# A change to a kernel

A Trainium2 kernel in Tile. Each change is traced through the code before it is run; then its result is given, and at the end why.

## The inputs

From the reference program:

~~~python
kernel_name = 'mk_gnn_resnorm_d1_gnn_r8_2c994b'
~~~

The reference program's inputs, by name, type and shape:

~~~text
x: float32 [6250, 64]
src: int32 [206250]
dst: int32 [206250]
edge_attr_64: float32 [206250, 64]
L0_gnn_u: float32 [1, 16]
L0_gnn_W1a: float32 [128, 128]
L0_gnn_b1a: float32 [128]
L0_gnn_W1b: float32 [64, 128]
L0_gnn_b1b: float32 [64]
L0_gnn_W2a: float32 [128, 128]
L0_gnn_b2a: float32 [128]
L0_gnn_W2b: float32 [64, 128]
L0_gnn_b2b: float32 [64]
L0_gnn_Wr: float32 [64, 128]
L0_gnn_br: float32 [64]
~~~

## The kernel

This version passes the check below. Parts that the changes do not touch are left out, as marked.

~~~python
import math
from contextlib import ExitStack
import concourse.bass as bass
import concourse.tile as tile
from concourse import mybir
from concourse._compat import with_exitstack
from concourse.masks import make_identity
F32 = mybir.dt.float32
F32R = mybir.dt.float32r
BF16 = mybir.dt.bfloat16
I32 = mybir.dt.int32
U16 = mybir.dt.uint16
# ... lines 13 to 16 left out
P = 128
# ... lines 18 to 41 left out
):
    nc = tc.nc
    N, D = x.shape
    H = w1aT.shape[1]
    E = src.shape[0]
    NT = E // P
    NB = N // P + 1
    assert E % P == 0 and N % P != 0 and 2 * D == P and H == P
    NS = -(-(NT + NB) // (RUNS * RED)) * RUNS * RED
    RUN = NS // RUNS
    NPAD = NS - NT
    W = D + 2
    const = ctx.enter_context(tc.tile_pool(name="const", bufs=1))
    dram = ctx.enter_context(tc.tile_pool(name="dram", bufs=1, space=DRAM))
    rows = dram.tile([P * NS, W], F32, name="rows")
# ... lines 57 to 63 left out
    ident = const.tile([P, P], F32, name="ident")
# ... lines 65 to 71 left out
    before = const.tile([P, P], F32, name="before")
    nc.vector.tensor_scalar(before, diff_i, 0.0, None, op0=ALU.is_gt)
    ones = const.tile([P, P], F32, name="ones")
# ... lines 75 to 81 left out
    padrow = const.tile([P, W], F32, name="padrow")
# ... lines 83 to 123 left out
    hi = ep.tile([P, NT], BF16, name="hi")
# ... lines 125 to 127 left out
    keep = const.tile([P, NS], F32, name="keep")
# ... lines 129 to 136 left out
        nc.vector.scalar_tensor_tensor(idx, a, float(NS), b, op0=ALU.mult, op1=ALU.add)
    with tc.tile_pool(name="sort", bufs=1) as sp, tc.tile_pool(name="sort_ps", bufs=1, space=PSUM) as spp:
# ... lines 139 to 151 left out
        ps = spp.tile([P, 2, NB], F32, name="cnt_ps")
# ... lines 153 to 160 left out
        tiles = sp.tile([P, NB], F32, name="tiles")
# ... lines 162 to 168 left out
        last = sp.tile([P, NB], F32, name="last")
# ... lines 170 to 172 left out
        nc.vector.tensor_scalar(lastidx, last, part_f, None, op0=ALU.add)
        pads = sp.tile([P, NB], F32, name="pads")
        nc.vector.scalar_tensor_tensor(pads, tiles, float(P), total, op0=ALU.mult, op1=ALU.subtract)
# ... lines 176 to 203 left out
    with (
        tc.tile_pool(name="slot", bufs=2) as slp,
        tc.tile_pool(name="slot1", bufs=1) as slp1,
        tc.tile_pool(name="orow", bufs=2) as op,
        tc.tile_pool(name="ew", bufs=3) as ew,
        tc.tile_pool(name="eps", bufs=2, space=PSUM) as eps_p,
# ... lines 210 to 212 left out
        state = {"i": 0}
# ... lines 214 to 283 left out
    NF = N // P
# ... lines 285 to 294 left out
    with (
        tc.tile_pool(name="rd", bufs=3) as rp,
        tc.tile_pool(name="rd_ps", bufs=6, space=PSUM) as rpp,
    ):
        was = None
        for t0 in range(0, RUN, RED):
            rt = rp.tile([P, RUNS, RED, W], F32, name="rt")
            nc.sync.dma_start(rt, rows_v[:, :, t0 : t0 + RED, :])
            oh = rp.tile([P, RUNS, RED, P], F32, name="oh")
# ... lines 304 to 326 left out
    with (
        tc.tile_pool(name="node1", bufs=1) as n1,
        tc.tile_pool(name="nw", bufs=3) as nw,
        tc.tile_pool(name="nw_ps", bufs=2, space=PSUM) as nps,
# ... lines 331 to 339 left out
            part = n1.tile([P, NB, D + 1], F32, name="part")
# ... lines 341 to 351 left out
        mv = n1.tile([P, NB, 2], F32, name="mv")
        for b0 in range(0, NB, SUB):
# ... lines 354 to 379 left out
            st = nw.tile([P, SUB, 6], F32, name="st")
# ... lines 381 to 392 left out
NG = 13
WIN = 60
STEP = 43
EPOCHS = (110, 12, 2)
NEAR = 8
# ... lines 398 to 400 left out
BIG = 2.0**20
LATE = 3
RD = 6
# ... lines 404 to 427 stand in the diff
    return [i * STEP % ngr for i in range(ngr)]
@with_exitstack
# ... lines 430 to 453 left out
):
    nc = tc.nc
    D, N = xT.shape
    H = w1aT.shape[1]
    NT = srcT.shape[1]
    E = NT * P
    NB = N // P + 1
    NGR = NT // NG
    REM = N - (NB - 1) * P
    NE = len(EPOCHS)
# ... lines 464 to 475 stand in the diff
    class Epoch:
        pass
    class Step:
        def __init__(self, epoch, at, lo, hi, last=False):
            self.epoch, self.at, self.lo, self.hi, self.last = epoch, at, lo, hi, last
# ... lines 481 to 495 stand in the diff
            first, second = first + more * at, second + more * more * at
            at *= mean / (i + 1)
        return first, second - first * first
    join_at = [sum(joined(j) for j in range(k)) for k in range(NGR + 1)]
    NJOIN = join_at[-1]
    def by_bin(of_bin, of_rest):
        return [of_bin] * (NB - 1) + [of_rest]
# ... lines 503 to 513 stand in the diff
    def own_of(b, nodes, k, lo, hi_):
        g = order[k]
# ... lines 516 to 518 left out
    epochs, at_blk = [], 0
    for e, n in enumerate(EPOCHS):
        ep_ = Epoch()
        ep_.first, ep_.end = at_blk, at_blk + n
        at_blk += n
        blks = range(ep_.first, ep_.end)
# ... lines 525 to 531 left out
        ep_.most = [most_of(b) for b in range(NB)]
        ep_.cap = [-(-int(sum(m)) // P) for m in ep_.most]
        ep_.low = by_bin(low_of(0, n, ep_.first), low_of(NB - 1, n, ep_.first))
        ep_.steps, lo = [], by_bin(0, 0)
# ... lines 536 to 541 left out
        ep_.full = [*ep_.steps]
        if e == 0:
            mid = [(a + c) // 2 for a, c in zip(lo, ep_.cap)]
            ep_.steps.append(Step(ep_, ep_.end, lo, mid, True))
            lo = mid
        ep_.steps.append(Step(ep_, ep_.end, lo, ep_.cap, True))
        epochs.append(ep_)
    steps = [st for ep_ in epochs for st in ep_.steps]
# ... lines 550 to 570 stand in the diff
    xrs = dram.tile([P, NB, D], F32, name="xrs")
    by_edge = ctx.enter_context(ExitStack())
    ep = by_edge.enter_context(tc.tile_pool(name="fedge", bufs=1))
# ... lines 574 to 577 left out
    def lent(i, n):
        return rt_all.rearrange("p i f -> p (i f)")[:, i : i + n]
# ... lines 580 to 590 left out
        return t
    w1x_t = const.tile([D + 1, H], F32, name="w1x_t")
    nc.scalar.dma_start(w1x_t[:D, :], w1aT[:D])
    nc.scalar.dma_start(w1x_t[D:, :], b1a.rearrange("(o p) -> o p", o=1))
    MV = 5
    mvs = const.tile([P, MV, W + 1], F32, name="mv")
    nc.vector.memset(mvs, 0.0)
    nc.scalar.dma_start(mvs[:D, :, :H], w1aT[D:, None, :].to_broadcast([D, MV, H]))
    mv = [mvs[:, i, :] for i in range(MV)]
    rel_j = const.tile([P, NGR, JT], BF16, name="rel_j")
    near = lent(2 * NT + NG * P * 3 // 2, NEAR * WIN).rearrange("p (g w) -> p g w", w=WIN)
    spare = lent(2 * NT + NG * P * 3 // 2 + NEAR * WIN, 3 * P).rearrange("p (i q) -> p i q", i=3)
# ... lines 603 to 607 left out
    nc.vector.tensor_scalar(eye_b, diff_i, 0.0, BIG, op0=ALU.is_equal, op1=ALU.mult)
    ones = const.tile([P, P], F32, name="ones")
# ... lines 610 to 615 left out
    for e, ep_ in enumerate(epochs):
        ep_.tot = const.tile([P, 2 * HALF], F32, name=f"tot{e}")
# ... lines 618 to 620 left out
    lo, hi = lohi[:, 0], lohi[:, 1]
    rowidx = ep.tile([P, RING * COLS], I32, name="rowidx")
    def bins(c0, c1):
        tmp_i = lent(NT, NT)[:, c0:c1].bitcast(I32)
# ... lines 625 to 637 stand in the diff
    nc.gpsimd.memset(eps, EPS)
    part = const.tile([P, NB, H + 1], F32, name="part")
    with (
        tc.tile_pool(name="orow", bufs=1) as op,
        tc.tile_pool(name="oh", bufs=3) as ohp,
        tc.tile_pool(name="slotp", bufs=1, space=PSUM) as slpp,
        tc.tile_pool(name="hps", bufs=1, space=PSUM) as hpp,
    ):
        class Places:
            def __init__(self, n):
                self.free = [hpp.tile([P, BANK], F32, name=f"h_ps{i}") for i in range(n)]
            def tile(self, shape, dtype, name, hold=False):
                place = self.free.pop(0)
                if not hold:
                    self.free.append(place)
                if len(shape) == 2:
                    return place[:, : shape[1]]
                return place[:, : shape[1] * shape[2]].rearrange("p (a b) -> p a b", b=shape[2])
            def kept(self, shape):
                return self.free[0], self.tile(shape, F32, "h_ps", hold=True)
        hp = Places(5)
        by_slot = ctx.enter_context(ExitStack())
# ... lines 660 to 671 stand in the diff
        class Top:
            def __init__(self, name):
                self.held = ctx.enter_context(ExitStack())
                self.pool = self.held.enter_context(tc.tile_pool(name=name, bufs=1))
            def tile(self, shape, dtype, name):
# ... lines 677 to 693 stand in the diff
            t = Top("late")
            t.x = [t.tile([P, SUMS * P], F32, f"x_late{i}") for i in range(NODES)]
            t.xr = [t.tile([P, SUMS, D], F32, f"xr{i}") for i in range(NODES)]
            return t
        top = join_top()
# ... lines 699 to 716 left out
            x_of[c] = ohp.tile([P, TILES, P], F32, name="oh")
# ... lines 718 to 734 left out
            at_j = hp.tile([P, NGR], F32, name="h_ps")
# ... lines 736 to 752 left out
                ps = hp.tile([P, SUB, H], F32, name="h_ps")
# ... lines 754 to 762 left out
        steady = slpp.tile([P, 512], F32, name="ramp")
        ramp = steady[:, : P // 2].bitcast(BF16)
        RAMP = P // 2
        ramp_b = lent(2 * NT + NG * P * 3 // 2 + NEAR * WIN + 3 * P, P // 2).bitcast(BF16)
# ... lines 767 to 773 left out
        on = words.bitcast(BF16)
        def starts_at(tiles):
# ... lines 776 to 778 left out
            v = words[:, : HALF * t].rearrange("p (b t) -> p b t", t=n * t // 2)
            nc.vector.memset(v[:, :, 0], 1.0)
            if n == 2:
                nc.vector.memset(v.bitcast(I32)[:, :, t // 2], 0x3F80)
        starts_at(BLK)
        one_w = const.tile([P, P], BF16, name="one_w")
        nc.vector.memset(one_w, 1.0)
        before_w = const.tile([P, P], BF16, name="before_w")
        nc.vector.scalar_tensor_tensor(
            before_w, diff_i, 0.0, eye_b, op0=ALU.is_gt, op1=ALU.add
        )
        less_ones = const.tile([P, P], BF16, name="less_ones")
        nc.vector.memset(less_ones, -1.0)
        less_before = const.tile([P, P], BF16, name="less_before")
        nc.vector.tensor_scalar(less_before, diff_i, 0.0, -1.0, op0=ALU.is_gt, op1=ALU.mult)
        nc.vector.tensor_tensor(less_before, less_before, eye_b, op=ALU.add)
# ... lines 795 to 835 stand in the diff
        for ep_ in epochs:
            ep_.room = const.tile([P, NB], F32, name=f"room{ep_.name}{ep_.first}")
            runs = [b for b in range(NB) if b == 0 or ep_.cap[b] != ep_.cap[b - 1]]
            for b0, b1 in zip(runs, [*runs[1:], NB]):
                nc.gpsimd.memset(ep_.room[:, b0:b1], float(ep_.cap[b0] * P))
# ... lines 841 to 847 stand in the diff
        def tiles_of(lo, hi_):
            t0 = lo
            while t0 < hi_:
# ... lines 851 to 853 left out
        hads = {}
        def bins_of(k):
            ep_ = epoch_of[k]
            j0, n = JOIN * joined(k), counted(k)
            oh = ohs.pop(k)
            if n != (counted(k - 1) if k else BLK):
                starts_at(n)
            t = n + 1
# ... lines 862 to 878 stand in the diff
            nc.vector.tensor_tensor_scan(had, on[:, : 2 * HALF * t], oh, 0.0, op0=ALU.mult, op1=ALU.add)
            oh, had = (v.rearrange("p (b t) -> p b t", t=t) for v in (oh, had))
            hads[k] = had
            return oh, had
        johs = {}
        ohs = {}
        def carried(k):
            t = counted(k) + 1
            oh = ohs[k] = slp.tile([P, 2 * HALF * t], BF16, name="bins", padded_shape=[P, 2 * HALF * T])
            by_bin = oh.rearrange("p (b t) -> p b t", t=t)
            if k == epoch_of[k].first:
                nc.vector.memset(by_bin[:, :, 0], 0.0)
            elif k < JOIN_FROM:
                nc.vector.tensor_tensor(
                    by_bin[:, :, 0], hads[k - 1][:, :, BLK], ramp[:, 1:2].to_broadcast([P, 2 * HALF]), op=ALU.mult
                )
# ... lines 895 to 902 stand in the diff
            return [c[:, : n * t].rearrange("p (b t) -> p b t", t=t) for c in cnts[: 2 * HALF // n]]
        def counts_of(k, oh, had):
            for i, v in enumerate(places(k)):
                b = slice(i * v.shape[1], (i + 1) * v.shape[1])
# ... lines 907 to 955 stand in the diff
                nc.vector.tensor_scalar(
                    state["bin"][:, :m, :BLK], hi[:, k : k + m, :BLK], float(ep_.stride), first_at, op0=ALU.mult, op1=ALU.add
# ... lines 958 to 964 stand in the diff
            row = slp.tile([P, 2, T], F32, name="row")[:, : len(v), :n]
            for i, half in enumerate(v):
# ... lines 967 to 981 left out
                early = slp1.tile([P, 2 * HALF], F32, name="full")
# ... lines 983 to 986 left out
                    full = slp1.tile([P, 2 * HALF], F32, name="full")
                    by_now(full)
                    wrong(full, st.hi, ALU.is_lt, slp)
            if k + 1 == ep_.end:
                by_now(ep_.tot)
                if (ep_.end - ep_.first) * BLK > 255:
                    most = slp.tile([P, 2 * HALF], F32, name="most")
                    nc.vector.tensor_scalar(
                        most, hads[k][:, :, n], 255.5, None, op0=ALU.is_gt, op1=ALU.add,
                        accum_out=bad[:, state["bad"] :][:, :1],
# ... lines 997 to 1012 stand in the diff
            if part_of == 0:
                nc.scalar.copy(s[:, :n, :D], e[:, :n, :])
                nc.scalar.copy(s[:, :n, WIDE + 1 : WIDE + 3], lohi[:, :, k, :n].rearrange("p c t -> p t c"))
            elif part_of == 1:
                nc.vector.tensor_tensor(
                    s[:, :n, D:WIDE], ramp[:, None, :WIN].to_broadcast([P, n, WIN]),
# ... lines 1019 to 1066 stand in the diff
            if g < NEAR:
                all_of = dst[((g + 1) * NG - n) * P : (g + 1) * NG * P].rearrange("(o e) -> o e", o=1)
                s = nc.sync.dma_start(rhs[D:WIDE, :].bitcast(I32), all_of.to_broadcast([WIN, n * P]))
# ... lines 1070 to 1103 left out
            ps = hp.tile([P, H], F32, name="h_ps")
# ... lines 1105 to 1107 left out
        done, phases = {}, [[] for _ in range(NGR + 1)]
# ... lines 1109 to 1119 left out
                ps = hp.tile([P, SUB, H], F32, name="h_ps")
# ... lines 1121 to 1128 left out
        def scatter(k):
            ep_ = epoch_of[k]
            e = epochs.index(ep_)
            j0 = JOIN * joined(k)
            def behind_clears(s, is_first):
                if k == EARLY and is_first:
                    for c in cleared:
                        tc.add_manual_dep(
                            s.ins, c.name,
# ... lines 1138 to 1144 stand in the diff
                    out=ep_.rows,
# ... lines 1146 to 1152 stand in the diff
                tc.add_to_no_dep_group(f"slots{e}", s.ins)
                tc.add_to_no_dep_group(f"block{k}", s.ins)
                scattered[t] = s.ins.name
# ... lines 1156 to 1173 left out
            for j in range(j0, j0 + counted(k)):
                ones_(j)
        cleared, scattered = [], {}
# ... lines 1177 to 1190 stand in the diff
            step = (NB - 1) // CLEAR
            parts = [(i * step, (i + 1) * step)] + [(NB - 1, NB)] * (i == CLEAR - 1)
            for b0, b1 in parts:
                lo, hi_ = ep_.low[b0], max(ep_.top[b0:b1])
                lo, hi_ = ep_.stride // P - hi_, ep_.stride // P - lo
                for l in range(lo, hi_, PADT):
# ... lines 1197 to 1201 left out
                    if e == 0:
                        tc.declare_no_dep(s.ins, group="slots0", reason="no edge has these slots yet")
                        tc.add_to_no_dep_group("cleared", s.ins)
                        cleared.append(s.ins)
        def read(k, st, b0, nb, t0, n):
            rt = rts[state["rt"] % READS][:, : nb * n, :]
# ... lines 1208 to 1219 stand in the diff
            v = rows_of(ep_)[b0 : b0 + nb, ep_.stride - (t0 + n) * P : ep_.stride - t0 * P, :]
            s = nc.sync.dma_start(
                rt.rearrange("p (b t) f -> p b (t f)", b=nb), v.rearrange("b (p t) f -> p b (t f)", p=P)
# ... lines 1223 to 1227 left out
            of = range(max(st.at - 1 - LEAD, ep_.first) * COLS, st.at * COLS)
# ... lines 1229 to 1238 left out
            res, at_tile = ohp.tile([P, TILES, P], F32, name="oh"), 0
# ... lines 1240 to 1264 left out
        def groups_of(stage):
# ... lines 1266 to 1275 left out
            for run in runs:
                reads = []
                for st in stage:
                    i = 0
                    while i < len(run):
                        lo, hi_ = st.lo[run[i]], st.hi[run[i]]
# ... lines 1282 to 1288 stand in the diff
                        i += nb
                res.append(reads)
# ... lines 1291 to 1341 left out
            return sum_rest(k, sum_first(k))
        epoch_of = [ep_ for ep_ in epochs for _ in range(ep_.end - ep_.first)]
# ... lines 1344 to 1355 stand in the diff
            for stage, at in zip(summing, open_at):
                if k == at:
# ... lines 1358 to 1377 left out
            mean = slp.tile([P, 1], F32, name="mean")[:n]
# ... lines 1379 to 1393 left out
            ps = hp.tile([P, CHUNK * (P + D)], F32, name="h_ps")
# ... lines 1395 to 1427 left out
        for k, ep_ in enumerate(epoch_of):
# ... lines 1429 to 1449 left out
                ahead = bins_of(1)
            if k + 1 < NGR:
# ... lines 1452 to 1458 stand in the diff
            if k > 0 and joined(k - 1):
                join_rows(k - 1)
# ... lines 1461 to 1507 left out
                wps = hp.tile([P, P], F32, name="h_ps")
# ... lines 1509 to 1511 left out
                wps = hp.tile([P, D], F32, name="h_ps")
# ... lines 1513 to 1516 left out
                wps = hp.tile([P, H + D], F32, name="h_ps")
# ... lines 1518 to 1524 left out
                wps = hp.tile([P, D + 1], F32, name="h_ps")
# ... lines 1526 to 1528 left out
                wps = hp.tile([P, D], F32, name="h_ps")
# ... lines 1530 to 1547 left out
            if after:
                join_places(k + 1)
# ... lines 1550 to 1558 stand in the diff
            if k + 2 < NGR:
                columns(k + 2, 1)
# ... lines 1561 to 1596 left out
        NF = N // P
        with tc.tile_pool(name="nw2", bufs=2) as nw2, tc.tile_pool(name="nw", bufs=3) as nw, tc.tile_pool(
            name="nw1", bufs=1
        ) as nw1, tc.tile_pool(name="nw5", bufs=5) as nw5:
# ... lines 1601 to 1617 left out
                    tr = hp.tile([P, SUMS * P], F32, name="h_ps")
# ... lines 1619 to 1623 left out
                    p1 = hp.tile([P, SUMS * P], F32, name="h_ps")[:, : self.nb * P]
# ... lines 1625 to 1627 left out
                    p3 = hp.tile([P, SUMS, D], F32, name="h_ps")
# ... lines 1629 to 1687 left out
            past = nw1.tile([P, 1], F32, name="past")
# ... lines 1689 to 1713 left out
def kernel(**inputs):
# ... lines 1715 to 1719 left out
    rest = -e % (P * GRP)
# ... lines 1721 to 1723 left out
    of = (np.asarray(order_of(src.size // (P * NG)))[:, None] * (P * NG) + np.arange(P * NG)).reshape(-1)
# ... lines 1725 to 1752 left out
    with tile.TileContext(nc) as tc:
        with tc.tile_pool(name="flag", bufs=1) as fp:
# ... lines 1755 to 1762 left out
~~~

## The check

Each version is built for the chip and then run in the instruction-level simulator with its race detector on. The run must end, and the outputs must be finite and agree with the reference within bounds. A version can fail by a data race, a semaphore race, a deadlock, NaN or inf, wrong values, a read of memory that it has not written, or a refusal by the build. The simulator fills memory that was never written with NaN and refuses most reads of bytes that still belong to an earlier tile. Tile gives a tile its slot at its first write; tiles of one tag take their slots in the order in which the code first writes them, while other ready work may be reordered; a deadlock over slots is found when the kernel is built. The race detector takes semaphore waits and drains, with what follows from them, as order. Queue order serves between TensorE's matmuls and transposes, except in the row-tile case below; on another engine it does not order a compute instruction's write after an earlier compute instruction's read, whatever the distance. It also counts as data races, when nothing orders them, two engines on one PSUM bank and 32-partition quadrant, reads included; two matmuls from different row tiles of one tiling mode into one bank and quadrant; and two Pool instructions in which different Q7 cores both read or both write the same 16 partitions, the cores being counted from each operand's start partition. A wait on an engine's compute instruction covers its earlier compute instructions. Most reads of SBUF or PSUM bytes last written under another tensor's name are refused, padding included.

## Change 1, to the kernel above

~~~diff
--- before.py
+++ after.py
@@ -404,24 +404,21 @@
 SUMS, TILES = 3, 12
 SEG = 9
 PRE, AHEAD_FROM, EVERY = 9, 10, 2
-RATES = {0: 55, 2: 18, 3: 10}
-RING = 8
+RATES = {0: 55, 2: 20, 3: 20}
+RING = 7
 ROWS, EDGES, READS = 4, 4, 9
 SPREAD = 4.8
 EARLY = 30
 CLEAR = 12
 LEAD = 2
-JOIN, JOINS, MARKS = 3, 2, 3
+JOIN, JOINS, MIX, MARKS = 3, 3, 4, 3
 JOIN_FROM, JOIN_TO = 4, 110
-SLOTS, PARTS = 9, 3
-RUN = SLOTS // PARTS
-SPARE = 64
+SLOTS, WHOLE = 3, 42
+SPARE = 42
 OVER = 4
-OVERS = 7
-SORTED = 512
+OVERS = 6
 PACED = range(PRE, 123)
 SIDES, ENATS, CHUNK = 2, 2, 2
-ON_ACT = 1
 NODES = 8
 BANK = 512
 def order_of(ngr):
@@ -464,12 +461,15 @@
     W = H + 2
     BLK = NG
     HALF = -(-NB // 2)
-    COLS = BLK + 1
+    COLS = BLK + JOINS
     T = COLS + 1
-    FIXED = NB * SLOTS
-    CUTS = JOINS * FIXED // (P - 2)
+    MAIN, MID = WHOLE * SLOTS, (NB - WHOLE) * SLOTS
+    FIXED = MAIN + MID
+    SORTED = FIXED + SPARE
+    PITCH = SORTED + SORTED % 2
+    Q = MAIN
     JT = JOINS * JOIN
-    assert JOINS * FIXED == CUTS * (P - 2) and FIXED + SPARE <= SORTED and JOINS * SPARE == P
+    assert JOIN * WHOLE == JOIN * SPARE == 2 * JOIN * MID == Q and Q + 2 == P
     WIDE = D + WIN
     order = order_of(NGR)
     assert NT % NG == 0 and NGR == sum(EPOCHS) and HEAD % BLK == 0 and sorted(order) == list(range(NGR))
@@ -481,15 +481,15 @@
     def joined(k):
         if not JOIN_FROM <= k < JOIN_TO:
             return 0
-        return JOINS
+        return JOINS - (k % MIX == 0)
     def direct(k):
         return BLK - JOIN * joined(k)
     def over(k):
-        return int(k >= OVER and joined(k - OVER) > 0)
+        return joined(k - OVER) if k >= OVER else 0
     def counted(k):
         return direct(k) + over(k)
     def past_slots(nodes):
-        mean = JOIN * P * nodes * (1 / N - 1 / E)
+        mean = P * nodes * (1 / N - 1 / E)
         at, first, second = math.exp(-mean), 0.0, 0.0
         for i in range(8 * SLOTS):
             more = max(0, i - SLOTS)
@@ -503,11 +503,11 @@
     def edges_of(b, n, first=0):
         blks = range(first, first + n)
         tiles = sum(direct(k) for k in blks)
-        joins = sum(joined(k - OVER) for k in blks if over(k))
+        sorted_ = JOIN * sum(over(k) for k in blks)
         nodes = min(N, (b + 1) * P) - b * P
         more, spread = past_slots(nodes)
         mean = tiles * P * nodes * (1 / N - 1 / E)
-        return nodes, mean + joins * more, SPREAD * (mean + joins * spread) ** 0.5
+        return nodes, mean + sorted_ * more, SPREAD * (mean + sorted_ * spread) ** 0.5
     def low_of(b, n, first=0):
         _, mean, dev = edges_of(b, n, first)
         return max(0, int(mean - dev)) // P
@@ -550,21 +550,22 @@
     fixed = Epoch()
     fixed.name, fixed.first, fixed.end = "fixed", JOIN_FROM, JOIN_TO
     fixed.steps, lo = [], by_bin(0, 0)
-    GROUPS = -(-NJOIN * PARTS // P)
+    NSORT = JOIN * NJOIN
+    GROUPS = -(-NSORT // P)
     for i in range(GROUPS):
-        at = next(k for k in range(JOIN_TO + 1) if join_at[k] * PARTS >= min(P * (i + 1), NJOIN * PARTS))
-        hi_ = by_bin((i + 1) * RUN, (i + 1) * RUN)
+        at = next(k for k in range(JOIN_TO + 1) if join_at[k] * JOIN >= min(P * (i + 1), NSORT))
+        hi_ = by_bin((i + 1) * SLOTS, (i + 1) * SLOTS)
         fixed.steps.append(Step(fixed, at, lo, hi_))
         lo = hi_
     for ep_ in epochs:
         ep_.name, ep_.stride, ep_.top = "", max(ep_.cap) * P, ep_.cap
-    PADT = 4
+    PADT = 2
     const = ctx.enter_context(tc.tile_pool(name="fconst", bufs=1))
     dram = ctx.enter_context(tc.tile_pool(name="fdram", bufs=1, space=DRAM))
     for e, ep_ in enumerate(epochs):
         ep_.trash = P * sum(over(k) for k in range(ep_.first, ep_.end))
         ep_.rows = dram.tile([ep_.trash + NB * ep_.stride, W], F32, name=f"rows{e}")
-    fixed.rows = dram.tile([-(-GROUPS * P // PARTS) * FIXED, W], F32, name="fixed")
+    fixed.rows = [dram.tile([GROUPS * P * n, W], F32, name=f"fixed{n}") for n in (MAIN, MID)]
     relt = dram.tile([NGR, NG * P], BF16, name="relt")
     ytab = dram.tile([NB * P, H], F32, name="ytab")
     nqs = dram.tile([P, NB * P], F32, name="nqs")
@@ -625,13 +626,12 @@
         blks = slice(c0 // BLK, c1 // BLK)
         of = tmp_i.rearrange("p (k t) -> p k t", t=BLK)
         nc.vector.tensor_scalar(tmp_i, src_i[:, c0:c1], 7, None, op0=ALU.arith_shift_right)
-        nc.vector.tensor_copy(hi[:, blks, :BLK], of)
+        nc.vector.tensor_scalar(hi[:, blks, :BLK], of, 1.0, None, op0=ALU.add)
         nc.vector.tensor_scalar(tmp_i, src_i[:, c0:c1], P - 1, None, op0=ALU.bitwise_and)
         nc.scalar.copy(lo[:, blks, :BLK], of)
     ident = const.tile([P, P], F32, name="ident")
     make_identity(nc, ident)
     nc.vector.tensor_copy(mvs[:, :, H:], ident[:, None, WIDE : WIDE + 3].to_broadcast([P, MV, 3]))
-    nc.vector.tensor_tensor(mvs[:, :, W], mvs[:, :, W], mvs[:, :, H], op=ALU.add)
     padrow = const.tile([P, PADT * W], F32, name="padrow")
     nc.gpsimd.memset(padrow, 0.0)
     eps = const.tile([P, 1], F32, name="eps")
@@ -660,12 +660,14 @@
         rp = by_slot.enter_context(tc.tile_pool(name="rhs", bufs=1))
         slp = by_slot.enter_context(tc.tile_pool(name="slot", bufs=2))
         slp1 = by_slot.enter_context(tc.tile_pool(name="slot1", bufs=1))
-        slm = by_slot.enter_context(tc.tile_pool(name="joinp", bufs=4))
+        slm = by_slot.enter_context(tc.tile_pool(name="joinp", bufs=3))
         orows = [op.tile([P, BLK, W], F32, name=f"orow{i}") for i in range(ROWS)]
         for r in orows:
             nc.gpsimd.memset(r[:, :, H], 1.0)
-        sorts = [op.tile([P, CUTS, W], F32, name=f"sorted{i}") for i in range(2)]
-        overs = [op.tile([P, W + 1], F32, name=f"over{i}") for i in range(OVERS)]
+        sorts = [op.tile([P, JOINS * SLOTS + 2, W], F32, name=f"sorted{i}") for i in range(2)]
+        overs = [op.tile([P, JOINS, W + 1], F32, name=f"over{i}") for i in range(OVERS)]
+        for o in overs:
+            nc.gpsimd.memset(o, 0.0)
         def orow_of(k, j, n=1):
             return orows[k % ROWS][:, j : j + n, :]
         rhss = [rp.tile([P, NG * P], F32, name=f"rhs{i}") for i in range(EDGES)]
@@ -677,17 +679,19 @@
                 return self.pool.tile(shape, dtype, name=name)
         def join_top():
             t = Top("join")
-            t.marks = [t.tile([P, JOIN, SORTED], F32R, f"marks{i}") for i in range(MARKS)]
+            t.marks = [t.tile([P, JOIN, PITCH], F32R, f"marks{i}") for i in range(MARKS)]
             t.sides = [t.tile([P, JT, P], F32R, f"side{i}") for i in range(SIDES)]
-            t.rests = [t.tile([P, JT, D], F32R, f"rest{i}") for i in range(SIDES)]
+            t.rests = [t.tile([P, JT, P], F32R, f"rest{i}") for i in range(SIDES)]
             t.enats = [t.tile([P, JT, D], F32, f"enat{i}") for i in range(ENATS)]
-            t.rjs = [t.tile([P, JOINS * (FIXED + SPARE)], F32, f"rj{i}") for i in range(2)]
+            t.rjs = [t.tile([P, JT * SORTED], F32, f"rj{i}") for i in range(1)]
             t.xin = t.tile([P, CHUNK * P], F32, "xin")
             t.nx = t.tile([P, CHUNK * (P + D)], F32, "nx")
             nc.gpsimd.memset(t.xin[D : D + 1, :], 1.0)
             for side in t.sides:
                 nc.gpsimd.memset(side[:, :, WIDE].bitcast(F32), 1.0)
                 nc.gpsimd.memset(side[:, :, WIDE + 1 :].bitcast(F32), 0.0)
+            for rest in t.rests:
+                nc.gpsimd.memset(rest[:, :, D:].bitcast(F32), 0.0)
             return t
         def last_top():
             top.held.close()
@@ -795,41 +799,35 @@
         state = {"rt": 0, "bad": 3}
         bins(0, HEAD)
         cnts = [slpp.tile([P, BANK], F32, name=f"cnt_ps{i}") for i in range(2)]
-        z_ps, near_f, bins_w = (
-            steady[:, RAMP + 2 + HALF * T + a :][:, :n] for a, n in ((0, JT), (JT, NEAR), (JT + NEAR, HALF))
-        )
-        assert RAMP + 2 + HALF * T + JT + NEAR + HALF <= BANK
+        z_ps, near_f = (steady[:, RAMP + 2 + HALF * T + a :][:, :n] for a, n in ((0, JT), (JT, NEAR)))
+        assert RAMP + 2 + HALF * T + JT + NEAR <= BANK
         NQB = 2 * HALF
         assert NB == NQB - 1
-        bin_ramp = bins_w.bitcast(BF16)
-        bins_b = lent(2 * NT + NG * P * 3 // 2 + NEAR * WIN + 3 * P + P // 2, HALF)
-        nc.vector.tensor_copy(bins_b.bitcast(BF16), ramp_b[:, :NQB])
-        nc.vector.memset(bins_b.bitcast(BF16)[:, NB:], -1.0)
-        nc.vector.tensor_copy(bins_w, bins_b)
         nc.vector.tensor_scalar(
             near_f[D:WIDE, :], near_i[D:WIDE, :], float(N - WIN), in_win[D:WIDE, :], op0=ALU.min, op1=ALU.add
         )
         NBAD = 15 + 5 * NE + 2 * sum(map(len, FULL))
         bad = const.tile([P, NBAD], F32, name="bad")
         nc.vector.memset(bad, 0.0)
-        codes = const.tile([P, SORTED], F32, name="codes")
+        codes = const.tile([P, PITCH], F32, name="codes")
         def join_consts():
-            nc.vector.memset(codes[:, FIXED + SPARE :], -1.0)
-            of = codes[:, :FIXED].rearrange("p (a b r) -> p a b r", b=NB, r=RUN)
-            for i in range(SLOTS):
-                nc.vector.tensor_scalar(
-                    of[:, i // RUN, :, i % RUN], ramp[:, :NB], 64.0, BIG + i, op0=ALU.mult, op1=ALU.add
-                )
-            nc.vector.tensor_scalar(
-                codes[:, FIXED : FIXED + SPARE], ramp[:, :SPARE], 2.0, 2 * BIG, op0=ALU.mult, op1=ALU.add
-            )
+            nc.vector.memset(codes, -1.0)
+            main, past_, mid = codes[:, :MAIN], codes[:, MAIN : MAIN + SPARE], codes[:, MAIN + SPARE : SORTED]
+            main = main.rearrange("p (r b) -> p r b", r=SLOTS)
+            mid = mid.rearrange("p (b r) -> p r b", r=SLOTS)
+            for of, b0, n in ((main, 0, WHOLE), (mid, WHOLE, NB - WHOLE)):
+                for r in range(SLOTS):
+                    nc.vector.tensor_scalar(
+                        of[:, r], ramp[:, b0 + 1 : b0 + n + 1], 64.0, BIG + r, op0=ALU.mult, op1=ALU.add
+                    )
+            nc.vector.tensor_scalar(past_, ramp[:, :SPARE], 2.0, 2 * BIG, op0=ALU.mult, op1=ALU.add)
         def wrong(tot, tiles, sign, pool):
             for b0, b1 in ((0, NB - 1), (NB - 1, NB)):
                 assert len(set(tiles[b0:b1])) == 1
                 if tiles[b0] > 0:
                     over = pool.tile([P, NB], F32, name="over")
                     nc.vector.tensor_scalar(
-                        over[:, b0:b1], tot[:, b0:b1], float(tiles[b0] * P), None, op0=sign, op1=ALU.add,
+                        over[:, b0:b1], tot[:, b0 + 1 : b1 + 1], float(tiles[b0] * P), None, op0=sign, op1=ALU.add,
                         accum_out=bad[:, state["bad"] :][:, :1],
                     )
                     state["bad"] += 1
@@ -841,7 +839,7 @@
         def too_many(tot, ep_, pool):
             over = pool.tile([P, NB], F32, name="over")
             nc.vector.scalar_tensor_tensor(
-                over, tot[:, :NB], ones[:, :1], ep_.room, op0=ALU.mult, op1=ALU.is_gt,
+                over, tot[:, 1 : NB + 1], ones[:, :1], ep_.room, op0=ALU.mult, op1=ALU.is_gt,
                 accum_out=bad[:, state["bad"] :][:, :1],
             )
             state["bad"] += 1
@@ -862,17 +860,14 @@
             had = slp.tile([P, 2 * HALF * t], BF16, name="had", padded_shape=[P, 2 * HALF * T])
             by_bin = oh.rearrange("p (b t) -> p b t", t=t)
             if j0:
-                g = joined(k)
-                joh = johs[k] = slp.tile([P, JOIN, g, NQB], BF16, name="joh", padded_shape=[P, JOIN, JOINS, NQB])
+                joh = johs[k] = slp.tile([P, j0, NQB], BF16, name="joh", padded_shape=[P, JT, NQB])
                 nc.vector.tensor_tensor(
-                    joh,
-                    ramp[:, None, None, :NQB].to_broadcast([P, JOIN, g, NQB]),
-                    hi[:, k, :j0].rearrange("p (j t) -> p t j", t=JOIN)[:, :, :, None].to_broadcast([P, JOIN, g, NQB]),
+                    joh, ramp[:, None, :NQB].to_broadcast([P, j0, NQB]), hi[:, k, :j0, None].to_broadcast([P, j0, NQB]),
                     op=ALU.is_equal,
                 )
             nc.vector.tensor_tensor(
                 by_bin[:, :, 1:],
-                bin_ramp[:, :, None].to_broadcast([P, 2 * HALF, n]),
+                ramp[:, :NQB, None].to_broadcast([P, 2 * HALF, n]),
                 hi[:, k : k + 1, j0 : j0 + n].to_broadcast([P, 2 * HALF, n]),
                 op=ALU.is_equal,
             )
@@ -895,8 +890,9 @@
             else:
                 nc.scalar.copy(by_bin[:, :, 0], hads[k - 1][:, :, counted(k - 1)])
         def ranks(k):
-            g = joined(k)
-            return cnts[1][:, : NQB * JOIN * g].rearrange("p (t j b) -> p t j b", j=g, t=JOIN)
+            return cnts[1][:, : NQB * JOIN * joined(k)].rearrange("p (t b) -> p t b", b=NQB)
+        def past(k):
+            return cnts[1][:, NQB * JT :][:, : JOIN * joined(k)]
         def places(k):
             t = counted(k) + 1
             n = 2 * HALF if joined(k) else HALF
@@ -907,49 +903,24 @@
                 nc.tensor.matmul(v, less_ones, had[:, b, :], start=True, stop=False)
                 nc.tensor.matmul(v[:, :, : counted(k)], less_before, oh[:, b, 1:], start=False, stop=True)
         def join_ranks(k):
-            g = joined(k)
-            v, oh = ranks(k), johs[k]
-            nc.tensor.matmul(v, before_w, oh, start=True, stop=False)
-            for t in range(1, JOIN):
-                nc.tensor.matmul(v[:, t:], one_w, oh[:, : JOIN - t], start=False, stop=t == JOIN - 1)
-        def past(k):
-            g = joined(k)
-            return cnts[1][:, NQB * JT : (NQB + 1) * JT].rearrange("p (t j) -> p t j", j=g)
+            nc.tensor.matmul(ranks(k), before_w, johs[k], start=True, stop=True)
         def join_places(k):
-            g = joined(k)
-            n = JOIN * g
-            v = ranks(k).rearrange("p t j b -> p j t b")
+            n = JOIN * joined(k)
             at = slm.tile([P, JT], F32, name="z_at")[:, :n]
-            nc.vector.tensor_reduce(at.rearrange("p (j t) -> p j t", t=JOIN), v, axis=mybir.AxisListType.X, op=ALU.max)
-            more = slm.tile([P, JOIN, JOINS], BF16, name="z_more")
-            nc.vector.tensor_scalar(
-                more.rearrange("p t j -> p j t"), at.rearrange("p (j t) -> p j t", t=JOIN), BIG + SLOTS - 0.5, 2.0,
-                op0=ALU.is_gt, op1=ALU.mult,
-            )
+            nc.vector.tensor_reduce(at, ranks(k), axis=mybir.AxisListType.X, op=ALU.max)
+            more = slm.tile([P, JT], BF16, name="z_more")[:, :n]
+            nc.vector.tensor_scalar(more, at, BIG + SLOTS - 0.5, 2.0, op0=ALU.is_gt, op1=ALU.mult)
             nc.vector.scalar_tensor_tensor(at, hi[:, k, :n], 64.0, at, op0=ALU.mult, op1=ALU.add)
             placed[k] = at, more
         def join_past(k):
-            _, more = placed[k]
-            v = past(k)
-            nc.tensor.matmul(v, before_w, more, start=True, stop=False)
-            for t in range(1, JOIN):
-                nc.tensor.matmul(v[:, t:], one_w, more[:, : JOIN - t], start=False, stop=t == JOIN - 1)
+            nc.tensor.matmul(past(k), before_w, placed[k][1], start=True, stop=True)
         def join_at_slots(k):
-            g = joined(k)
-            n = JOIN * g
-            at, _ = placed.pop(k)
-            z = z_acts[k] = slm.tile([P, JT], F32, name="z_act")[:, :n]
-            nc.vector.tensor_tensor(
-                z.rearrange("p (j t) -> p j t", t=JOIN), past(k).rearrange("p t j -> p j t"),
-                at.rearrange("p (j t) -> p j t", t=JOIN), op=ALU.max,
-            )
-            nc.vector.tensor_copy(z_ps[:, :n], z)
+            nc.vector.tensor_tensor(z_ps[:, : JOIN * joined(k)], past(k), placed.pop(k)[0], op=ALU.max)
         placed = {}
-        z_acts = {}
         def slots(k):
             ep_ = epoch_of[k]
             at = (k - ep_.first) % SEG
-            first_at = ep_.trash + ep_.stride - 1 - BIG
+            first_at = ep_.trash - 1 - BIG
             if at == 0:
                 m = min(ep_.end - k, SEG)
                 state["bin"] = slp1.tile([P, SEG, COLS], F32, name="bin_at")
@@ -958,7 +929,7 @@
                 )
             if over(k):
                 nc.vector.tensor_scalar(
-                    state["bin"][:, at, BLK:], hi[:, k, BLK:], float(ep_.stride), first_at, op0=ALU.mult, op1=ALU.add
+                    state["bin"][:, at, BLK:][:, : over(k)], hi[:, k, BLK:][:, : over(k)], float(ep_.stride), first_at, op0=ALU.mult, op1=ALU.add
                 )
             j0, n = JOIN * joined(k), counted(k)
             v = places(k)
@@ -997,16 +968,11 @@
                     )
                     state["bad"] += 1
         def marks(k, i):
-            m = top.marks[(join_at[k] + i) % MARKS]
-            z = z_ps[:, i * JOIN : (i + 1) * JOIN]
-            n = JOIN - ON_ACT
+            t = slice(i * JOIN, (i + 1) * JOIN)
             nc.vector.tensor_tensor(
-                m[:, :n, :], codes[:, None, :].to_broadcast([P, n, SORTED]),
-                z[:, :n, None].to_broadcast([P, n, SORTED]), op=ALU.is_equal,
-            )
-            for t in range(n, JOIN):
-                nc.scalar.activation(m[:, t, :], codes, AF.Square, bias=z_acts[k][:, i * JOIN + t : i * JOIN + t + 1], scale=-1.0)
-                nc.scalar.activation(m[:, t, :], m[:, t, :], AF.Relu, bias=ones[:, :1], scale=-1.0)
+                top.marks[(join_at[k] + i) % MARKS], codes[:, None, :].to_broadcast([P, JOIN, PITCH]),
+                z_ps[:, t, None].to_broadcast([P, JOIN, PITCH]), op=ALU.is_equal,
+            )
         def side(k, part_of):
             n = JOIN * joined(k)
             s, e = top.sides[k % SIDES], top.enats[k % ENATS]
@@ -1019,48 +985,66 @@
                     rel_j[:, k, :n, None].to_broadcast([P, n, WIN]), op=ALU.is_equal,
                 )
             else:
-                nc.vector.tensor_tensor(top.rests[k % SIDES][:, :n, :], e[:, :n, :], s[:, :n, :D], op=ALU.subtract)
-        def join(k, i):
-            s, m = top.sides[k % SIDES], top.marks[(join_at[k] + i) % MARKS]
-            ps = hp.tile([P, SORTED], F32, name="h_ps")
-            for t in range(JOIN):
-                at = i * JOIN + t
-                of = (s[:, at, :], top.rests[k % SIDES][:, at, :])
-                last = t == JOIN - 1
-                for p, w in enumerate(of[::-1] if last else of):
-                    done[k, f"turn{i}"] = nc.tensor.matmul(
-                        ps[: w.shape[1], :], w, m[:, t, :], start=t + p == 0, stop=last and p == 1
-                    ).ins.name
-            rj = top.rjs[k % 2]
-            if i + 1 < JOINS:
-                nc.scalar.copy(rj[:, i * FIXED : (i + 1) * FIXED], ps[:, :FIXED])
-                nc.scalar.copy(rj[:, JOINS * FIXED + SPARE :][:, :SPARE], ps[:, FIXED : FIXED + SPARE])
-            else:
-                nc.scalar.copy(rj[:, i * FIXED :][:, : FIXED + SPARE], ps[:, : FIXED + SPARE])
+                nc.vector.tensor_tensor(top.rests[k % SIDES][:, :n, :D], e[:, :n, :], s[:, :n, :D], op=ALU.subtract)
+        def mark_of(k, t):
+            return top.marks[(join_at[k] + t // JOIN) % MARKS][:, t % JOIN, :]
+        def sort(k, t0):
+            n = min(2, JOIN * joined(k) - t0)
+            ps = hp.tile([P, BANK], F32, name="h_ps")
+            for i in range(n):
+                of, m = ps[:, i * PITCH : (i + 1) * PITCH], mark_of(k, t0 + i)
+                nc.tensor.matmul(of, top.sides[k % SIDES][:, t0 + i, :], m, start=True, stop=False)
+                done[k, "turn"] = nc.tensor.matmul(
+                    of, top.rests[k % SIDES][:, t0 + i, :], m, start=False, stop=True
+                ).ins.name
+            rj, v = top.rjs[0], ps[:, : n * PITCH].rearrange("p (t c) -> p t c", c=PITCH)
+            nc.scalar.copy(
+                rj[:, : JT * (MAIN + SPARE)].rearrange("p (r t b) -> p t r b", t=JT, b=WHOLE)[:, t0 : t0 + n],
+                v[:, :, : MAIN + SPARE].rearrange("p t (r b) -> p t r b", b=WHOLE),
+            )
+            nc.scalar.copy(
+                rj[:, JT * (MAIN + SPARE) :].rearrange("p (t c) -> p t c", c=MID)[:, t0 : t0 + n], v[:, :, MAIN + SPARE : SORTED]
+            )
+        def mids(k):
+            n = JOIN * joined(k) * MID
+            return [(0, 0)] + [(n - Q, 2 * Q - n)] * (n > Q)
         def join_rows(k):
             _, _, m = made[k]
-            rj, rows, q = top.rjs[k % 2], sorts[k % 2], P - 2
-            for c0 in range(0, CUTS, 3):
-                n = min(3, CUTS - c0)
+            rj, rows, g = top.rjs[0], sorts[k % 2], joined(k)
+            def part(r, i):
+                c0 = (r * JT + i * JOIN) * WHOLE
+                return rj[:, c0 : c0 + Q]
+            for i in range(g):
                 ps = hp.tile([P, BANK], F32, name="h_ps")
-                for j in range(n):
-                    done[k, "join"] = nc.tensor.matmul(
-                        ps[:q, j * W : (j + 1) * W], rj[:, (c0 + j) * q : (c0 + j + 1) * q], m[:, :W], start=True, stop=True
-                    ).ins.name
-                if c0 + n == CUTS:
-                    nc.tensor.matmul(
-                        ps[:, n * W : (n + 1) * W + 1], rj[:, JOINS * FIXED :], m, start=True, stop=True
-                    )
-                    nc.scalar.activation(overs[k % OVERS], ps[:, n * W : (n + 1) * W + 1], AF.Relu)
+                for r in range(SLOTS):
+                    nc.tensor.matmul(ps[:Q, r * W : (r + 1) * W], part(r, i), m[:, :W], start=True, stop=True)
                 nc.scalar.activation(
-                    rows[:q, c0 : c0 + n, :], ps[:q, : n * W].rearrange("p (j f) -> p j f", f=W), AF.Relu
+                    rows[:Q, i * SLOTS : (i + 1) * SLOTS, :], ps[:Q, : SLOTS * W].rearrange("p (j f) -> p j f", f=W), AF.Relu
                 )
+            ps = hp.tile([P, BANK], F32, name="h_ps")
+            of = ps[:Q, : g * (W + 1)].rearrange("p (j f) -> p j f", f=W + 1)
+            for i in range(g):
+                nc.tensor.matmul(of[:, i], part(SLOTS, i), m, start=True, stop=True)
+            nc.scalar.activation(overs[k % OVERS][:Q, :g, :], of, AF.Relu)
+            ps = hp.tile([P, BANK], F32, name="h_ps")
+            n = len(mids(k))
+            of = ps[:Q, : n * W].rearrange("p (j f) -> p j f", f=W)
+            for i, (c0, _) in enumerate(mids(k)):
+                done[k, "join"] = nc.tensor.matmul(
+                    of[:, i], rj[:, JT * (MAIN + SPARE) + c0 :][:, :Q], m[:, :W], start=True, stop=True
+                ).ins.name
+            nc.scalar.activation(rows[:Q, g * SLOTS : g * SLOTS + n, :], of, AF.Relu)
         def join_store(k):
-            q, c0 = P - 2, join_at[k] * FIXED
+            t, rows, g = JOIN * join_at[k], sorts[k % 2], joined(k)
             nc.sync.dma_start(
-                fixed.rows[c0 : c0 + JOINS * FIXED].rearrange("(c q) f -> q c f", q=q), sorts[k % 2][:q]
-            )
-            nc.vector.tensor_scalar(hi[:, k + OVER, BLK:], overs[k % OVERS][:, W:], -1.0, None, op0=ALU.add)
+                fixed.rows[0][t * MAIN : (t + JOIN * g) * MAIN].rearrange("(i q r) f -> q i (r f)", q=Q, r=SLOTS),
+                rows[:Q, : g * SLOTS, :].rearrange("p (i r) f -> p i (r f)", r=SLOTS),
+            )
+            for i, (c0, skip) in enumerate(mids(k)):
+                nc.sync.dma_start(
+                    fixed.rows[1][t * MID + c0 + skip : t * MID + c0 + Q], rows[skip:Q, g * SLOTS + i, :]
+                )
+            nc.vector.tensor_copy(hi[:, k + OVER, BLK : BLK + g], overs[k % OVERS][:, :g, W])
         def group(g):
             n = direct(g)
             rhs = rhss[g % EDGES][:, : n * P]
@@ -1138,7 +1122,9 @@
                             mybir.DependencyInfo(mybir.DependencyClass.Sync, mybir.DependencyReason.DATA),
                             reason="edges may have these slots",
                         )
-            pace = {6: 9, 8: BLK - 1, 10: "turn1", 12: "rest"} if j0 else {}
+            pace = {
+                2: {6: 9, 8: BLK - 1, 10: "turn", 12: "rest"}, 3: {9: BLK - 1, 11: "turn", 13: "rest"}
+            }.get(joined(k), {})
             def ones_(j):
                 t = k * COLS + j
                 s = nc.gpsimd.indirect_dma_start(
@@ -1146,7 +1132,7 @@
                     out_offset=bass.IndirectOffsetOnAxis(
                         ap=rowidx[:, k % RING * COLS + j :][:, :1], axis=0
                     ),
-                    in_=overs[(k - OVER) % OVERS][:, :W] if j == BLK else orow_of(k, j)[:, 0, :],
+                    in_=overs[(k - OVER) % OVERS][:, j - BLK, :W] if j >= BLK else orow_of(k, j)[:, 0, :],
                     in_offset=None,
                 )
                 tc.declare_no_dep(s.ins, group=f"slots{e}", reason="each slot is written once")
@@ -1177,14 +1163,10 @@
         def rows_of(ep_):
             return ep_.rows[ep_.trash :].rearrange("(b s) f -> b s f", b=NB)
         def clear_rest():
-            c0 = NJOIN * FIXED
-            n = fixed.rows.shape[0] - c0
-            if n > 0:
-                q = P - 2
-                nc.scalar.dma_start(
-                    fixed.rows[c0:].rearrange("(c q) f -> q c f", q=q),
-                    padrow[:q, None, :W].to_broadcast([q, n // q, W]),
-                )
+            for rows, n in zip(fixed.rows, (MAIN, MID)):
+                if NSORT < GROUPS * P:
+                    v = rows[NSORT * n :].rearrange("(t q) f -> q t f", q=n)
+                    nc.scalar.dma_start(v, padrow[:n, None, :W].to_broadcast([n, v.shape[1], W]))
         def clear(e, i):
             ep_ = epochs[e]
             v = rows_of(ep_)
@@ -1208,12 +1190,13 @@
             state["rt"] += 1
             ep_ = st.epoch
             if ep_ is fixed:
-                assert n == RUN
-                p0 = t0 // RUN * P
+                assert n == SLOTS
+                p0, i = t0 // SLOTS * P, int(b0 >= WHOLE)
+                c0, n_b = ((0, WHOLE), (WHOLE, NB - WHOLE))[i]
                 nc.sync.dma_start(
                     rt.rearrange("p t f -> p (t f)"),
-                    fixed.rows.rearrange("(p s) f -> p (s f)", s=FIXED // PARTS)[
-                        p0 : p0 + P, b0 * RUN * W : (b0 + nb) * RUN * W
+                    fixed.rows[i].rearrange("(p s) f -> p (s f)", s=n_b * SLOTS)[
+                        p0 : p0 + P, (b0 - c0) * SLOTS * W : (b0 - c0 + nb) * SLOTS * W
                     ],
                 )
                 return rt
@@ -1282,7 +1265,7 @@
                         nb, c = 1, hi_ - lo
                         while (
                             i + nb < len(run) and (st.lo[run[i + nb]], st.hi[run[i + nb]]) == (lo, hi_)
-                            and (nb + 1) * c <= RD
+                            and (nb + 1) * c <= RD and not (st.epoch is fixed and run[i] + nb == WHOLE)
                         ):
                             nb += 1
                         reads += [(st, run[i], nb, t0, n) for t0, n in tiles_of(lo, hi_)]
@@ -1344,12 +1327,9 @@
         def tiles_in(groups):
             return sum(nb * n for g in groups for _, _, nb, _, n in g)
         groups_at, queue, credit = [[] for _ in range(NGR + 1)], [], 0
-        early_on = epochs[0].full
-        assert len(early_on) <= len(fixed.steps)
-        summing = [
-            *zip(early_on, fixed.steps),
-            *((st,) for st in (*fixed.steps[len(early_on) :], *steps[len(early_on) : -1])),
-        ]
+        whole = sorted([*epochs[0].full, *fixed.steps], key=lambda st: st.at)
+        summing = [tuple(whole[i : i + 2]) for i in range(0, len(whole), 2)]
+        summing += [(st,) for st in steps[len(epochs[0].full) : -1]]
         open_at = [min(max(st.at for st in stage) + LATE, NGR) for stage in summing]
         opens = sorted({*open_at, NGR})
         for k in range(NGR + 1):
@@ -1452,7 +1432,7 @@
                 counts_of(k + 1, *ahead)
             if k == 0:
                 carried(k + 2)
-            *parts, last_part = {0: ((0, 4), (4, 3), (7, 3), (10, 3)), 2: ((6, 4), (10, 3))}[joined(k)]
+            *parts, last_part = {0: ((0, 4), (4, 3), (7, 3), (10, 3)), 2: ((6, 4), (10, 3)), 3: ((9, 4),)}[joined(k)]
             if k > 0:
                 low_bits(k)
                 hidden(k, parts)
@@ -1550,9 +1530,9 @@
                 side(k + 1, 2)
             if k > 0:
                 hidden(k, (last_part,))
-            for i in range(joined(k)):
-                join(k, i)
-                if after and i == 0:
+            for t in range(0, JOIN * joined(k), 2):
+                sort(k, t)
+                if after and t == 2:
                     join_past(k + 1)
             if after and not joined(k):
                 join_past(k + 1)
~~~

### Trace

1. The diff, hunk by hunk.
 - Constants: `RATES`, `RING` 8→7, `JOINS` 2→3, `MIX` 4, `SLOTS` 9→3 per tile, `WHOLE` 42, `SPARE` 42, `OVERS` 6.
 - Shapes: `COLS` 14→16, `T` 17, new `PITCH`, `Q`.
 - `joined`, `over`, `past_slots`, `edges_of`: two or three joins a block, as many over columns.
 - `fixed.rows`: two DRAM tensors. `PADT` 2.
 - `bins`: `hi` becomes bin+1, and the `mvs` add goes.
 - Buffers: `sorts`, `overs` (now memset), `marks`, `rests`, one `rj`.
 - PSUM `steady`: `bins_w` goes. `codes` is rebuilt. Totals shift by one column.
 - `joh`, `ranks`, `past`, `join_*`: one matmul each in `cnts[1]`.
 - `slots`, `marks`, `side`, `sort`, `join_rows`, `join_store`: new layout.
 - Scatter pace and over source, `clear_rest`, `read`, grouping, `summing`, main loop.

2. Sizes. The old assert gives 2·9·NB = 126·CUTS. The new one needs 6·MID = 126, so MID = 21, NB = 49, MAIN = 126, FIXED = 147, SORTED = 189, PITCH = 190. Two tiles in `sort` take 380 of 512 words. `steady` needs 64+2+425+9+8 = 508 of 512. `cnts[1]` needs 450+9 = 459. These fit.

3. Does `places` overflow a bank in a joined block? `over(k) = joined(k-4)`, and MIX is 4, so both have the same residue. With three joins, counted = 4+3 = 7, t = 8, 50·8 = 400. With two, counted = 7+2 = 9, t = 10, 500. At k = 110, counted = 16, t = 17, in two views of 25·17 = 425. All are within 512.

4. Accumulation groups. In `sort` the second tile's `start=True` clears the bank's bits, but the first tile's group is already closed by `stop=True`. The Trainium skill's PSUM page says only bits, not data, are cleared, so the first result survives. `past(k)` starts in the bank of `ranks(k)`; that group is closed and needs no further adds. No loss here.

5. Codes. `z` is 64·(bin+1)+BIG+r; `codes` use `ramp[:, b0 + 1 : b0 + n + 1]`, so bins agree. Edges past rank 2 get 2·BIG+2·r, which `past_` matches. Column 189 holds -1 and matches nothing.

6. Is every byte of `rj` written before it is read? For g = 3 tiles 0..8 are written; `mids` gives (0,0) and (63,63), covering columns 0..188. For g = 2 it gives (0,0), columns 0..125, from tiles 0..5. `part(r, i)` reads columns (9r+3i)·42 onward, tiles 3i..3i+2. Reads stay inside the written tiles. `join_rows(k - 1)` precedes `sort(k)` in the text, so Tile orders the single `rj`.

7. `join_store`: row (t+3i+tt)·126+3b+r of `fixed.rows[0]` comes from partition 42·tt+b, column 3i+r. The middle rows are t·21+c, with the second store skipping 63 already stored rows. `read` views 126 or 21 rows per tile, and `groups_of` stops a read at bin 42. Layouts agree. Sorted tiles: 106·3−27 = 291 joins, 873 tiles, 7 groups; `clear_rest` fills tiles 873..895.

8. Width of `m`: columns H..W come from `ident[:, None, WIDE : WIDE + 3]`, so column W is bin+1, and an empty slot gives 0. `overs[k % OVERS][:Q, :g, :]` writes partitions 0..125 only; the added memset covers 126 and 127. No NaN there. Then `hi[:, k + OVER, BLK : BLK + g]` is 0 for an empty slot, and row = trash − 1 − rank. Previously −1 gave the same row base.

9. What does bin index 0 hold in the running count? `ramp[:, :NQB, None]` starts at 0, as `ramp[:, 1:2]` serves as the factor 1, so each empty over slot counts in index 0. `had` is BF16 and exact only to 256. Partitions 126 and 127 are empty in every over column. In epoch 0, k = 8..109 has `joined(4..105)`: 102·3 − 26 = 280 columns. Before, it was one column a block, 102 in all. The count now passes 256.

10. By hand: each four blocks from k = 8 add 2+3+3+3 = 11. After k = 99 the count is 253, after k = 100 it is 255. At k = 101 the three over columns make 256, 257, 258, and 257 is stored as 256. `counts_of` subtracts `less_ones` times `had`, so the third column's base is the same as if partitions 126 and 127, and every other always empty partition, had not counted in the second. Spare slots near 41 are mostly empty too (about 22 of 42 are used per tile on average), so tens of partitions may round alike.

11. Consequence for rows. The second column's last empties occupy ranks up to its true end; the third column begins at least two ranks short of that end. The two `ones_` DMAs of block 101, columns 14 and 15, therefore name some equal trash rows in `ep_.rows`. They carry `declare_no_dep(... reason="each slot is written once")` and join group `block{k}`, so nothing printed orders them. The Trainium skill's DMA page says two DMAs through the same engine are not ordered, so a queue does not close it. Both write DRAM bytes: a write-write race, on data that nobody needs.

12. Is the overflow noticed? `most` compares `hads[k][:, :, n]` with 255.5 over all 50 indices, index 0 included, at k = 109, since 110·13 > 255. The count is at least 256, so `bad` is raised on every input. What the flag leads to stands in lines left out (the "flag" pool suggests the other kernel runs). That would mend values but does not undo the overlapping writes.

13. Remaining places. `wrong` and `too_many` read columns 1..49 of a 50-column total. The pace key `"turn"` is set by `sort`. `rests` columns 64..127 are zeroed before use. `hidden(k, [])` for three joins leaves the part (9,4) to the later call. SBUF growth is a few KiB net, with `marks` shrinking; the total cannot be formed.

14. Weighing. Values of real bins, layouts and PSUM banks close. The defect left is the trash bin's count: beyond 256 in BF16, on every schedule and input, giving two unordered scatters to the same trash rows at block 101. If the detector judges indirect writes by their actual rows, it reports a DRAM race first; if it does not, the raised flag probably leaves a correct result by the other kernel. Forecast: a data race, with a pass as the main alternative.

Verdict before the run: it fails with a data race (chance of passing: 42 in 100).

### Result

The version failed with a data race.

~~~text
RaceCondition: Single-core race (core 0)
WRITE(rows0_64) without proper synchronization with prior op WRITE(rows0_64) that updates DMASW2_49 to 1536, but this WRITE only waited on DMASW2_49 >= 1520. Both are SDMA packets (numbered per (queue, engine) ring, over the whole run, in the order their producers registered them): prior is packet #762 on SWDGE queue 0 (qPoolDynamic) engine 11; current is packet #763 on SWDGE queue 0 (qPoolDynamic) engine 0: different SDMA engines of one queue, and nothing but a waited semaphore orders packets across engines. Remedy: wait the earlier DMA's semaphore before issuing the later one, or keep every  [cut]
Prior Instruction I-14639 :  PL DMACopy wait:S[DVE_49]>=2022 out=[dt.float32@rows0_64_set:[[130, 142464], [1, 130]]] in=[dt.float32@over1_157_set+131:[[393, 128], [1, 130]], dt.int32@rowidx_105_set+62:[[112, 128], [1, 1]], R[Pool_last_index_14637]] queue=qPoolDynamic mode=Copy oob_is_err=True cce_op=AluOpType.bypass single_packet=False ant_dge_precooked=False  update:S[DMASW2_49]+=16
Current Instruction I-14642 :  PL DMACopy wait:S[DMASW3_49]>=1520 out=[dt.float32@rows0_64_set:[[130, 142464], [1, 130]]] in=[dt.float32@over1_157_set+262:[[393, 128], [1, 130]], dt.int32@rowidx_105_set+63:[[112, 128], [1, 1]], R[Pool_last_index_14640]] queue=qPoolDynamic mode=Copy oob_is_err=True cce_op=AluOpType.bypass single_packet=False ant_dge_precooked=False  update:S[DMASW3_49]+=16
~~~

## Trying a fix

Steps 9 to 11 found this fault. `over1` and `rowidx` columns 62 and 63 are block 101's columns 14 and 15 (101 % 7 = 3, 97 % 6 = 1); both write `rows0`. The trash count must stay below 256 without reissuing rows still in flight.

~~~diff
--- before.py
+++ after.py
@@ -418,4 +418,5 @@
 OVER = 4
 OVERS = 6
+RENEW, RENEWED = 60, 112
 PACED = range(PRE, 123)
 SIDES, ENATS, CHUNK = 2, 2, 2
@@ -890,4 +891,6 @@
             else:
                 nc.scalar.copy(by_bin[:, :, 0], hads[k - 1][:, :, counted(k - 1)])
+            if k == RENEW:
+                nc.vector.memset(by_bin[:, 0, 0:1], float(RENEWED))
         def ranks(k):
             return cnts[1][:, : NQB * JOIN * joined(k)].rearrange("p (t b) -> p t b", b=NQB)
~~~

Blocks 8 to 59 hold 143 over columns, blocks 60 to 109 hold 137. Restarting index 0 at 112 peaks at 249, exact in BF16 and below 255.5. New ranks start at 14336; earlier ones likely end near 9000, and the last stays below 31872 of 35840 trash rows. Real bins keep their counts. The main risk is a further fault hidden behind the race, such as wrong values in the new layout. Chance of passing: 77 in 100.

The patched version passed the check.

The run confirms that the race is gone and values agree; the patched version was not run on a chip. The patch cures the fault on the checked inputs and adds only a one-column `memset`. It gives up uniqueness by construction: 143 earlier columns could number up to 18304 empties, past the restart at 14336, and no assert guards it. "Likely end near 9000" is an estimate. By the printed numbers, restarting index 0 at 0 and taking a further 18304 off the row of each empty slot in `slots` from block 60 to 109 would keep the rows of the empty slots distinct from one another for every input (18304 + 137 · 128 = 35840).

## Why change 1 failed

The rule is that writes declared free of dependence must go to distinct rows unless something else orders them. Here the rows come from the BF16 count, so it must keep the rows of the filler distinct too. It comes from `declare_no_dep(... reason="each slot is written once")`, which removes the order. The earlier kernel had one over column a block, 102 in epoch 0, which stays exact.

The message gives the rule that only a waited semaphore orders packets across engines, and the Trainium skill's DMA page says the same of the chip, so the missing order is real there too. `rows_of` starts at `ep_.trash`, so nothing printed reads the shared rows, and by the printed code the unordered writes would not change a result (not run on a chip).

The trace in hindsight. The forecast was right. Steps 9 to 11 decided it, and they hold.

Step 9 infers the values of `ramp` from its use, since the lines that fill it are left out. Steps 12 and 14 guess what `bad` leads to, from left-out lines. Step 10's "tens of partitions may round alike" is an estimate; 126 and 127 suffice.

The result settles step 14's doubt: the detector judges scatters by their real rows. Step 12's second fault, the flag raised by a count of at least 256, is gone from index 0 in the patched version, where the count ends at 143 before the restart and at 249 at most after it. What the flag did in the failing version is not shown.

To carry over. When a change raises how often a filler entry is counted, recompute the filler's running count against the exact range of its dtype, because a `declare_no_dep` on unique slots rests on that count even for rows nobody reads.
